# A change to a kernel

A Trainium2 kernel in raw Bass. Each change is traced through the code before it is run; then its result is given, and at the end why.

## The kernel

This version passes the check below. Parts that the changes do not touch are left out, as marked.

~~~python
from contextlib import ExitStack
import concourse.bass as bass
from concourse import mybir
HIGH_ON_ACT, LOW_ON_DVE = (1, 3, 5, 7), (0, 3, 6)
F32 = mybir.dt.float32
F16 = mybir.dt.float16
BF16 = mybir.dt.bfloat16
I32 = mybir.dt.int32
ALU = mybir.AluOpType
ACT = mybir.ActivationFunctionType
AXIS = mybir.AxisListType
P = 128
RMAX = bass.bass_isa.ReduceOp.max
EPS = 1e-5
ROUND = 1.5 * 2.0 ** 23
MASKED = -1e30
FP8_STEP = 1.5 * 2.0 ** 20
FP8_MIN_NORMAL = 2.0 ** -6
class Step:
    def __init__(self, sem):
        self.sem, self.value = sem, 0
class Program:
    def __init__(self, nc, ctx):
        self.nc, self.ctx, self.steps = nc, ctx, {}
        self.queues = {e: [] for e in ("sync", "scalar", "vector", "gpsimd", "tensor")}
    def step(self, name):
        if name not in self.steps:
            self.steps[name] = Step(self.ctx.enter_context(self.nc.semaphore(name)))
        return self.steps[name]
    def put(self, engine, build, after=(), done=None, by=1):
        step = self.step(done) if done else None
        self.queues[engine].append((list(after), build, step, by))
        if step is None:
            return None
        step.value += by
        return (step, step.value)
    def load(self, queue, out, in_, after=(), done=None):
        eng = {"sync": self.nc.sync, "scalar": self.nc.scalar, "gpsimd": self.nc.gpsimd}[queue]
        return self.put(queue, lambda: eng.dma_start(out, in_), after, done, 16)
    def emit(self, block):
        for engine, queue in self.queues.items():
            def run(eng, queue=queue):
                waited = {}
                for after, build, step, by in queue:
# ... lines 45 to 54 left out
                    if step is not None:
                        made.then_inc(step.sem, by)
            {"sync": block.sync, "scalar": block.scalar, "vector": block.vector,
             "gpsimd": block.gpsimd, "tensor": block.tensor}[engine](run)
class Ring:
    def __init__(self, tiles):
        self.tiles, self.free, self.at = tiles, [[] for _ in tiles], 0
    def take(self):
        i = self.at % len(self.tiles)
        self.at += 1
        waits, self.free[i] = self.free[i], []
        return i, self.tiles[i], waits
    def release(self, i, *tokens):
        self.free[i] += [t for t in tokens if t is not None]
def decoder_kernel(nc, x, skip, ctx_in, w_qkv, w_proj, k_turned, w_gate, w_up, w_down,
                   gate_scale, up_scale, down_scale, x1_dram, wq8_dram, out, parts=3):
    V, S, G, T = nc.vector, nc.scalar, nc.gpsimd, nc.tensor
    B, N, C = x.shape
    HEADS, D = 16, C // 16
    CB = C // P
    NT = N // P
    M_HEADS, M_POS = k_turned.shape[0], N // k_turned.shape[0]
    INNER = w_gate.shape[1]
    IB = INNER // P
    SCORE_SCALE = float(D) ** -0.5
    with ExitStack() as ctx:
        prog = Program(nc, ctx)
        put, load = prog.put, prog.load
        def sb(where, name, shape, dt):
            return where.enter_context(nc.sbuf_tensor(name, shape, dt))
        def pb(where, name, shape, dt):
            return where.enter_context(nc.psum_tensor(name, shape, dt))
# ... lines 87 to 91 left out
        PIECE = 512
# ... lines 93 to 117 left out
        z = put("gpsimd", lambda: G.affine_select(
            out=pick[:], in_=pick[:], compare_op=ALU.is_ge, fill=0.0, base=0,
            pattern=[[-3, HEADS], [0, P]], channel_multiplier=1), [z], "const")
        part1_const = put("gpsimd", lambda: G.affine_select(
            out=pick[:], in_=pick[:], compare_op=ALU.is_ge, fill=0.0, base=2,
            pattern=[[3, HEADS], [0, P]], channel_multiplier=-1), [z], "const")
        x_ring = Ring([q(f"x_sb{i}", [P, NT, C], F32) for i in range(6)])
        stats = q("stats", [P, NT, 6], F32)
        small = [q(f"small{i}", [P, 24], F32) for i in range(2)]
        xn = q("xn", [P, NT, C], F32)
        xq = q("xq", [P, NT, C], BF16)
        xqT = Ring([q(f"xqT{i}", [P, CB, N], BF16) for i in range(2)])
        diag = q("diag", [P, NT, P], F32)
        cbc = Ring([q(f"cbc{i}", [P, N], F32) for i in range(2)])
        state = {}
        hold = {"s1": [], "s0": [], "st0": [], "st1": [], "pv": [], "xn": [], "xq": [], "diag": [], "rest": [],
                "mparts": [], "o_sb": [], "oq": [], "oqT": [], "osmall": [], "stats": [], "sm0": [], "sm1": []}
        def normalise(b):
            st = state[b] = {}
            xi, xs, fr = x_ring.take()
            st["x"] = (xi, xs)
            view = x[b].rearrange("(t p) c -> p t c", p=P)
            got = st["x_in"] = load("sync", xs[:], view, fr, f"x_in{xi}")
            yield
            sm = small[b % 2]
            key = f"sm{b % 2}"
            mean, var = sm[:, 0:2 * NT:2], sm[:, 1:2 * NT:2]
            rstd, shift, am, inv, c = (sm[:, 4 + 2 * j:6 + 2 * j] for j in range(5))
            for t in range(NT):
                a = put("vector", lambda t=t: V.bn_stats(stats[:, t, :], xs[:, t, :]), [got] + hold["stats"], "ln")
                a = put("vector", lambda t=t: V.bn_aggr(sm[:, 2 * t:2 * t + 2], stats[:, t, :]), [a] + hold[key], "ln")
            hold["stats"] = [a]
            a = put("vector", lambda: V.tensor_scalar(rstd, var, EPS, None, ALU.add), [a], "ln")
            r = put("gpsimd", lambda: G.tensor_tensor(rstd, rstd, minus_half[:, 0:NT], ALU.pow), [a, const_ready], "rstd")
            yield
            a = put("vector", lambda: V.scalar_tensor_tensor(out=shift, in0=mean, scalar=-1.0, in1=rstd,
                                                             op0=ALU.mult, op1=ALU.mult), [r], "ln")
            for t in range(NT):
                n = put("scalar", lambda t=t: S.activation(
                    xn[:, t, :], xs[:, t, :], ACT.Identity, bias=shift[:, t:t + 1], scale=rstd[:, t:t + 1]),
                    [a] + hold["xn"], "xn")
# ... lines 159 to 171 left out
            for t in range(NT):
                dg = put("gpsimd", lambda t=t: G.tensor_scalar(diag[:, t, :], ident[:], c[:, t:t + 1], 0.0, ALU.mult, ALU.add),
                         [a] + hold["diag"], "diag")
            hold[key] = [n]
            yield
            qz = put("vector", lambda: V.tensor_scalar(xq[:], xn[:], ROUND, None, ALU.subtract), [n] + hold["xq"], "xq")
            hold["xn"] = [qz]
            mi, bank, fr = misc.take()
            for t in range(NT):
                tr = put("tensor", lambda t=t, bank=bank: T.matmul(
                    bank[:, t * P:(t + 1) * P], ones[:], diag[:, t, :], start=True, stop=True),
                    [dg] + fr, "cbc_pe" if t == NT - 1 else None)
            hold["diag"] = [tr]
            ci, cc, fr = cbc.take()
# ... lines 186 to 191 left out
            for cb in range(CB):
                for t in range(NT):
                    last = cb == CB - 1 and t == NT - 1
                    tr = put("tensor", lambda cb=cb, t=t, bb=bb: T.transpose(
                        bb[:, cb, t * P:(t + 1) * P], xq[:, t, cb * P:(cb + 1) * P], ident_b[:]),
                        [qz, const_ready] + fr, "xqT_pe" if last else None)
            hold["xq"] = [tr]
            ti, tt, fr = xqT.take()
            e = put("scalar", lambda tt=tt, bb=bb: S.activation(tt[:], bb, ACT.Copy), [tr] + fr, "xqT")
            misc.release(mi, e)
            st["xqT"] = (ti, tt, e)
            yield
        def drain(gen):
            for _ in gen:
                pass
        WB = 4
        with ExitStack() as prep:
# ... lines 209 to 234 left out
            for i in range(4):
# ... lines 236 to 244 left out
                for ob in range(WB):
# ... lines 246 to 254 left out
                    e = put("scalar", lambda dst=dst, o0=o0, src=src: S.activation(
                        dst[:, :, o0:o0 + P], src, ACT.Copy), [tr], "wT")
                    misc.release(mi, e)
                tern.release(ti, tr)
            weights_ready = e
        qkt = Ring([q(f"qkt{i}", [P, 2, N], F32) for i in range(2)])
        GQ = C // P
        R = P // D
        qkhl = Ring([q(f"qkhl{i}", [P, 2, 2, GQ, N], F16) for i in range(2)])
        packs = Ring([q(f"pack{i}", [P, 2, R, GQ, N], F16) for i in range(3)])
        v32 = Ring([q(f"v32{i}", [P, C], F32) for i in range(2)])
        VW = 2 * D + 1
        vhl = Ring([q(f"vhl{i}", [P, NT, HEADS, VW], F16) for i in range(3)])
        negmax = Ring([q(f"negmax{i}", [P, NT, HEADS], F32) for i in range(2)])
        rest = q("rest", [P, NT, HEADS], F32)
        mparts = q("mparts", [P, NT, P], BF16)
        nmT = Ring([q(f"nmT{i}", [P, N], BF16) for i in range(2)])
        pT = Ring([q(f"pT{i}", [P, 6, P], F32) for i in range(2)])
        pH = Ring([q(f"pH{i}", [P, 6, P], F16) for i in range(2)])
        pL = Ring([q(f"pL{i}", [P, 6, P], F16) for i in range(2)])
        oraw = Ring([q(f"oraw{i}", [P, NT, HEADS, VW], F32) for i in range(2)])
        o_sb = q("o_sb", [P, NT, HEADS, D], F32)
        oq = q("oq", [P, NT, C], BF16)
        oqT = q("oqT", [P, CB, N], BF16)
        osmall = q("osmall", [P, 3 * NT + NT * HEADS], F32)
        attn_banks = part1.enter_context(ExitStack())
        s_n1 = pb(attn_banks, "s_n1", [P, 2, N], F32)
        s_n0 = pb(attn_banks, "s_n0", [P, 512], F32)
        st_diag = pb(attn_banks, "st_diag", [P, 4, P], F32)
        st_off = pb(attn_banks, "st_off", [P, 4, P], F32)
        pv = pb(attn_banks, "pv", [P, 512], F32)
# ... lines 286 to 288 left out
        def project(b):
            st = state[b]
            ti, xT, xT_ready = st["xqT"]
            ci, cc, cc_ready = st["cbc"]
            hi_i, hl, hl_free = qkhl.take()
            pi, pack, pk_free = packs.take()
            st["pack"] = (pi, pack)
            packed = []
            c = st["c"]
            per = GQ // 2
            def multiply(g2):
                mi, bank, fr = misc.take()
                qk, g0 = g2 // per, (g2 % per) * 2
                for g in range(2):
                    o0 = qk * C + (g0 + g) * P
                    for cb in range(CB):
                        mm = put("tensor", lambda g=g, o0=o0, cb=cb: T.matmul(
                            bank[:, g * N:(g + 1) * N], wqkvT[:, cb, o0:o0 + P], xT[:, cb, :],
                            start=cb == 0, stop=cb == CB - 1), [xT_ready, weights_ready] + fr,
                            "qk_pe" if g == 1 and cb == CB - 1 else None)
                return mi, bank, mm
            def scaled(mi, bank, mm):
                ki, kt, fr = qkt.take()
                a = put("vector", lambda: V.tensor_tensor(
                    kt[:], bank[:].rearrange("p (g n) -> p g n", g=2), cc[:].unsqueeze(1).broadcast_to([P, 2, N]),
                    ALU.mult), [mm, cc_ready] + fr, "qk_scaled")
                misc.release(mi, a)
                return ki, kt, a
            def split_pack(g2, ki, kt, a):
                qk, g0 = g2 // per, (g2 % per) * 2
                h = put("scalar", lambda: S.activation(hl[:, 0, qk, g0:g0 + 2, :], kt[:], ACT.Copy),
                        [a] + hl_free, "qk_high")
                lo = put("gpsimd", lambda: G.tensor_tensor(
                    hl[:, 1, qk, g0:g0 + 2, :], kt[:], hl[:, 0, qk, g0:g0 + 2, :], ALU.subtract),
                    [h] + hl_free, "qk_low")
                qkt.release(ki, lo, h)
                if g2 % per == per - 1:
                    for j in range(4):
                        part = j // 2 if qk == 0 else j % 2
                        for r in range(R):
                            got = load("sync", pack[j * D:(j + 1) * D, qk, r, :, :],
                                       hl[r * D:(r + 1) * D, part, qk, :, :],
                                       [h, lo] + pk_free, f"packed{qk}_{pi}")
                    packed.append(got)
            vi, vt, v_free = vhl.take()
            def multiply_v(t):
                mi, bank, fr = misc.take()
                for cb in range(CB):
                    mm = put("tensor", lambda cb=cb: T.matmul(
                        bank[:], xT[:, cb, t * P:(t + 1) * P], wqkvT[:, cb, 2 * C:3 * C],
                        start=cb == 0, stop=cb == CB - 1), [xT_ready] + fr, "v_pe" if cb == CB - 1 else None)
                return mi, bank, mm
            def scaled_v(t, mi, bank, mm):
                wi, vf, fr = v32.take()
                a = put("scalar", lambda: S.activation(vf[:], bank[:], ACT.Copy, scale=c[:, t:t + 1]),
                        [mm, st["c_ready"]] + fr, "v_scaled")
                misc.release(mi, a)
                return wi, vf, a
            def split_v(t, wi, vf, a):
                vf3 = vf[:].rearrange("p (h d) -> p h d", h=HEADS)
                h = put("vector", lambda: V.tensor_copy(vt[:, t, :, 0:D], vf3), [a] + v_free, "v_high")
                lo = put("gpsimd", lambda: G.tensor_tensor(
                    vt[:, t, :, D:2 * D], vf3, vt[:, t, :, 0:D], ALU.subtract), [h] + v_free, "v_low")
                v32.release(wi, lo, h)
                return lo
            m = multiply(0)
            yield
            kt = scaled(*m)
            m = multiply(1)
            yield
            for g2 in range(2, 2 * per + 1):
                split_pack(g2 - 2, *kt)
                kt = scaled(*m)
                m = multiply(g2) if g2 < 2 * per else multiply_v(0)
                yield
            split_pack(2 * per - 1, *kt)
            qkhl.release(hi_i, *packed)
            cbc.release(ci, kt[2])
            st["packed"] = packed
            v0 = scaled_v(0, *m)
            m = multiply_v(1)
            xqT.release(ti, m[2])
            yield
            split_v(0, *v0)
            v1 = scaled_v(1, *m)
            hold[f"sm{b % 2}"].append(v1[2])
            yield
            st["v"] = (vi, vt, split_v(1, *v1))
            yield
        def head_at(h):
            return h % R, h // R
        def row_max(b, p):
            st = state[b]
            pi, pack = st["pack"]
            if p == 0:
                st["negmax"] = negmax.take()
            nm, nm_free = st["negmax"][1], st["negmax"][2]
            for hh in range(2):
                r, g = head_at(2 * p + hh)
                put("tensor", lambda hh=hh, r=r, g=g: T.matmul(
                    s_n1[:, hh, :], pack[:, 0, r, g, P:N], pack[:, 1, r, g, :], start=True, stop=False),
                    st["packed"] + hold["s1"])
                a1 = put("tensor", lambda hh=hh: T.matmul(
                    s_n1[:, hh, P:N], ident_b[:], mask[:], start=False, stop=True), [part1_const],
                    "s_pe" if hh else None)
            for hh in range(2):
                r, g = head_at(2 * p + hh)
                put("tensor", lambda hh=hh, r=r, g=g: T.matmul(
                    s_n0[:, hh * P:(hh + 1) * P], pack[:, 0, r, g, 0:P], pack[:, 1, r, g, 0:P], start=True, stop=False),
                    hold["s0"])
                a0 = put("tensor", lambda hh=hh: T.matmul(
                    s_n0[:, hh * P:(hh + 1) * P], ident_b[:], mask[:], start=False, stop=True), [],
                    "s_pe" if hh else None)
            st[("s", p)] = (a1, a0)
        def take_max(b, p):
            st = state[b]
            nm, nm_free = st["negmax"][1], st["negmax"][2]
            a1, a0 = st[("s", p)]
            m1 = put("vector", lambda: V.tensor_reduce(out=nm[:, 1, 2 * p:2 * p + 2], in_=s_n1[:], op=ALU.max,
                                                       axis=AXIS.X, negate=True), [a1] + nm_free, "max")
            m0 = put("vector", lambda: V.tensor_reduce(
                out=nm[:, 0, 2 * p:2 * p + 2], in_=s_n0[:, 0:2 * P].rearrange("p (h n) -> p h n", h=2), op=ALU.max,
                axis=AXIS.X, negate=True), [a0], "max")
            hold["s1"], hold["s0"] = [m1], [m0]
            st["max_done"] = m0
        def max_rows(b):
            st = state[b]
            ni, nm, _ = st["negmax"]
            cols = mparts[:, :, 0:3 * HEADS].rearrange("p t (h j) -> p t h j", j=3)
            a = put("vector", lambda: V.tensor_copy(cols[:, :, :, 0], nm[:]), [st["max_done"], set_once] + hold["mparts"], "mpart")
            a = put("vector", lambda: V.tensor_tensor(rest[:], nm[:], cols[:, :, :, 0], ALU.subtract), [a], "mpart")
            negmax.release(ni, a)
            a = put("vector", lambda: V.tensor_copy(cols[:, :, :, 1], rest[:]), [a], "mpart")
            a = put("vector", lambda: V.tensor_tensor(cols[:, :, :, 2], rest[:], cols[:, :, :, 1], ALU.subtract), [a], "mpart")
            yield
            mi, bank, fr = misc.take()
            bb = bank[:].bitcast(BF16)
            for t in range(NT):
                tr = put("tensor", lambda t=t, bb=bb: T.transpose(bb[:, t * P:(t + 1) * P], mparts[:, t, :], ident_b[:]),
                         [a] + fr, "mT_pe" if t == NT - 1 else None)
            hold["mparts"] = [tr]
            ni, nt, fr = nmT.take()
            e = put("scalar", lambda nt=nt, bb=bb: S.activation(nt[:], bb[:, 0:N], ACT.Copy), [tr] + fr, "mT")
            misc.release(mi, e)
            st["nmT"] = (ni, nt, e)
            yield
        def probabilities(b, p):
            st = state[b]
            pi, pack = st["pack"]
            ni, nt, nt_ready = st["nmT"]
            def score_block(bank, at, h, key, query, free):
                r, g = head_at(h)
                keys, queries = slice(key * P, (key + 1) * P), slice(query * P, (query + 1) * P)
                put("tensor", lambda: T.matmul(bank[:, at, :], pack[:, 1, r, g, keys], pack[:, 0, r, g, queries],
                                               start=True, stop=False), free)
                return put("tensor", lambda: T.matmul(bank[:, at, :], pick[:, h, :], nt[:, queries],
                                                      start=False, stop=True), [nt_ready], "st_pe")
            for hh in range(2):
                for tile in range(2):
                    a0 = score_block(st_diag, 2 * hh + tile, 2 * p + hh, tile, tile, hold["st0"])
            for hh in range(2):
                a1 = score_block(st_off, hh, 2 * p + hh, 0, 1, hold["st1"])
            ti, pt, fr = pT.take()
            e0 = put("scalar", lambda: S.activation(pt[:, 0:4, :], st_diag[:], ACT.Exp, scale=ws[:, 4:5]),
                     [a0, ws_ready] + fr, "exp")
            e1 = put("scalar", lambda: S.activation(pt[:, 4:6, :], st_off[:, 0:2, :], ACT.Exp, scale=ws[:, 4:5]),
                     [a1], "exp")
            hold["st0"], hold["st1"] = [e0], [e1]
            st[("e", p)] = (ti, pt, e0, e1)
            if p == HEADS // 2 - 1:
                packs.release(pi, a1)
                nmT.release(ni, a1)
        def causal(b, p):
            ti, pt, e0, e1 = state[b][("e", p)]
            m = put("gpsimd", lambda: G.affine_select(
                out=pt[:, 0:4, :], in_=pt[:, 0:4, :], compare_op=ALU.is_ge, fill=0.0, base=0,
                pattern=[[0, 4], [1, P]], channel_multiplier=-1), [e0], "causal")
            state[b][("m", p)] = m
        def split(b, p):
            ti, pt, e0, e1 = state[b][("e", p)]
            m = state[b][("m", p)]
            hi_i, ph, fr_h = pH.take()
            lo_i, pl, fr_l = pL.take()
            if p in HIGH_ON_ACT:
                h = put("scalar", lambda: S.activation(ph[:], pt[:], ACT.Copy), [m, e1] + fr_h, "p_high_act")
            else:
                h = put("vector", lambda: V.tensor_copy(ph[:], pt[:]), [m, e1] + fr_h, "p_high")
            if p in LOW_ON_DVE:
                lo = put("vector", lambda: V.tensor_tensor(pl[:], pt[:], ph[:], ALU.subtract), [h] + fr_l, "p_low_dve")
            else:
                lo = put("gpsimd", lambda: G.tensor_tensor(pl[:], pt[:], ph[:], ALU.subtract), [h] + fr_l, "p_low")
            pT.release(ti, h, lo)
            state[b][("p", p)] = (hi_i, ph, lo_i, pl, h, lo)
        def weigh(b, p):
            st = state[b]
            hi_i, ph, lo_i, pl, h_ready, lo_ready = st[("p", p)]
            vi, vt, v_ready = st["v"]
            if p == 0:
                st["oraw"] = oraw.take()
            ow, ow_free = st["oraw"][1], st["oraw"][2]
            acc = pv[:, 0:NT * 2 * VW].rearrange("p (t h w) -> p t h w", t=NT, h=2)
            first = True
            for t in range(NT):
                for hh in range(2):
                    terms = [(src, mt) for mt in range(t + 1) for src in (ph, pl)]
                    for n, (src, mt) in enumerate(terms):
                        block = 2 * hh + t if mt == t else 4 + hh
                        last = t == NT - 1 and hh == 1 and n == len(terms) - 1
                        mm = put("tensor", lambda t=t, hh=hh, src=src, mt=mt, block=block, n=n, k=len(terms): T.matmul(
                            acc[:, t, hh, :], src[:, block, :], vt[:, mt, 2 * p + hh, :],
                            start=n == 0, stop=n == k - 1),
                            ([h_ready, lo_ready, v_ready] + hold["pv"]) if first else [], "pv_pe" if last else None)
                        first = False
            e = put("scalar", lambda: S.activation(ow[:, :, 2 * p:2 * p + 2, :], acc, ACT.Copy), [mm] + ow_free, "pv_out")
            hold["pv"] = [e]
            pH.release(hi_i, mm)
            pL.release(lo_i, mm)
            if p == HEADS // 2 - 1:
                vhl.release(vi, mm)
                st["weighed"] = e
        def finish(b):
            st = state[b]
            oi, ow, _ = st["oraw"]
            done = st["weighed"]
            xi, xs = st["x"]
            am, inv, c2 = (osmall[:, NT * j:NT * (j + 1)] for j in range(3))
            rl = osmall[:, 3 * NT:3 * NT + NT * HEADS].rearrange("p (t h) -> p t h", t=NT)
            a = put("vector", lambda: V.reciprocal(rl, ow[:, :, :, 2 * D]), [done] + hold["osmall"], "o")
            o = put("gpsimd", lambda: G.tensor_tensor(o_sb[:], ow[:, :, :, 0:D], ow[:, :, :, D:2 * D], ALU.add),
                    [done] + hold["o_sb"], "o_sum")
            oraw.release(oi, a, o)
            yield
            a = put("vector", lambda: V.tensor_tensor(
                o_sb[:], o_sb[:], rl.unsqueeze(3).broadcast_to([P, NT, HEADS, D]), ALU.mult), [a, o], "o")
            flat = o_sb[:].rearrange("p t h d -> p t (h d)")
            a = put("vector", lambda: V.tensor_reduce(out=am, in_=flat, op=ALU.max, axis=AXIS.X,
                                                      apply_absolute_value=True), [a], "o")
            a = put("vector", lambda: V.tensor_scalar(am, am, ws[:, 0:1], EPS, ALU.mult, ALU.max), [a], "o")
            a = put("vector", lambda: V.reciprocal(inv, am), [a], "o")
            a = put("vector", lambda: V.tensor_scalar(inv, inv, 127.0, ws[:, 0:1], ALU.mult, ALU.mult), [a], "o")
            a = put("vector", lambda: V.tensor_scalar(c2, am, 1.0 / 127.0, ws[:, 2:3], ALU.mult, ALU.mult), [a], "o")
            yield
            for t in range(NT):
                n = put("scalar", lambda t=t: S.activation(
                    flat[:, t, :], flat[:, t, :], ACT.Copy, bias=ROUND, scale=inv[:, t:t + 1]), [a], "o_round")
            yield
            qz = put("vector", lambda: V.tensor_scalar(oq[:], flat, ROUND, None, ALU.subtract), [n] + hold["oq"], "oq")
            hold["o_sb"] = [qz]
            yield
            mi, bank, fr = misc.take()
            bb = bank[:].bitcast(BF16).rearrange("p (c n) -> p c n", c=CB)
            for cb in range(CB):
                for t in range(NT):
                    last = cb == CB - 1 and t == NT - 1
                    tr = put("tensor", lambda cb=cb, t=t, bb=bb: T.transpose(
                        bb[:, cb, t * P:(t + 1) * P], oq[:, t, cb * P:(cb + 1) * P], ident_b[:]),
                        [qz] + fr, "oqT_pe" if last else None)
            hold["oq"] = [tr]
            e = put("scalar", lambda bb=bb: S.activation(oqT[:], bb, ACT.Copy), [tr] + hold["oqT"], "oqT")
            misc.release(mi, e)
            yield
            for t in range(NT):
                mi, bank, fr = misc.take()
                for cb in range(CB):
                    mm = put("tensor", lambda t=t, cb=cb, bank=bank: T.matmul(
                        bank[:], oqT[:, cb, t * P:(t + 1) * P], wprojT[:, cb, :],
                        start=cb == 0, stop=cb == CB - 1), [e] + fr, "proj_pe" if cb == CB - 1 else None)
                yield
                a = put("vector", lambda t=t, bank=bank: V.scalar_tensor_tensor(
                    out=xs[:, t, :], in0=bank[:], scalar=c2[:, t:t + 1], in1=xs[:, t, :],
                    op0=ALU.mult, op1=ALU.add), [mm, st["ln_done"], st["x_in"]], "x1")
                misc.release(mi, a)
            hold["oqT"] = [mm]
            hold["osmall"] = [a, n]
            stored = load("sync", x1_dram[b * N:(b + 1) * N, :].rearrange("(t p) c -> p t c", p=P), xs[:], [a],
                          f"x1_out{xi}")
            x_ring.release(xi, stored)
            x1_stored[xi] = stored
            del state[b]
        x1_stored = {}
        fw_raw = Ring([q(f"fw_raw{i}", [P, PIECE], F32) for i in range(2)])
# ... lines 570 to 574 left out
        def ffn_weight_pieces():
            sources = []
            for m, w in ((0, w_gate), (1, w_up)):
                for cb in range(CB):
                    for o in range(INNER // PIECE):
                        sources.append((m, cb * (INNER // PIECE) + o, w[cb * P:(cb + 1) * P, o * PIECE:(o + 1) * PIECE]))
            for ib in range(IB):
                sources.append((2, ib, w_down[ib * P:(ib + 1) * P, :]))
            for m, n, src in sources:
                ri, raw, fr = fw_raw.take()
                got = load("sync", raw[:], src, fr, f"fw_in{ri}")
                yield
                pi, pw, fr = fw_pow.take()
                oi, wo, fo = fw_out.take()
                a = put("vector", lambda raw=raw, pw=pw: V.tensor_scalar(
                    pw[:].bitcast(I32), raw[:].bitcast(I32), 0x7F800000, None, ALU.bitwise_and), [got] + fr, "fw")
                a = put("vector", lambda pw=pw: V.tensor_scalar(pw[:], pw[:], FP8_MIN_NORMAL, FP8_STEP, ALU.max, ALU.mult),
                        [a], "fw")
                a = put("gpsimd", lambda raw=raw, pw=pw: G.tensor_tensor(raw[:], raw[:], pw[:], ALU.add), [a], "fw_add")
                a = put("gpsimd", lambda raw=raw, pw=pw, wo=wo: G.tensor_tensor(wo[:], raw[:], pw[:], ALU.subtract),
                        [a] + fo, "fw_add")
                fw_raw.release(ri, a)
                fw_pow.release(pi, a)
                r = None
                if m < 2:
                    r = put("vector", lambda wo=wo, m=m, n=n: V.tensor_reduce(
                        out=wmax[:, m, n:n + 1], in_=wo[:], op=ALU.max, axis=AXIS.X, apply_absolute_value=True),
                        [a], "fw_max")
                    fw_stored["max"] = r
                stored = load("sync", wq8_dram[m, n], wo[:], [a], f"fw_out{oi}")
                fw_out.release(oi, stored, r)
                fw_stored[oi] = stored
                yield
            yield
        PAIRS = HEADS // 2
        PROB, SPLIT, WEIGH = PAIRS + 2, PAIRS + 3, PAIRS + 4
        NORM_AT, PROJECT_AT = -2 * PAIRS, -PAIRS
        weights = ffn_weight_pieces()
        drain(project(0))
        running = []
        for t in range(PROJECT_AT, B * PAIRS + WEIGH + PAIRS + 2):
            def pair(lag):
                return divmod(t - lag, PAIRS) if 0 <= t - lag < B * PAIRS else None
            b, at = divmod(t - NORM_AT, PAIRS)
            if at == 0 and 2 <= b < B:
                running.append(normalise(b))
            b, at = divmod(t - PROJECT_AT, PAIRS)
            if at == 0 and 1 <= b < B:
                running.append(project(b))
            b, at = divmod(t - WEIGH - PAIRS, PAIRS)
            if at == 0 and 0 <= b < B:
                running.append(finish(b))
            if pair(1):
                take_max(*pair(1))
            if pair(SPLIT):
                split(*pair(SPLIT))
            if pair(PAIRS) and pair(PAIRS)[1] == 0:
                running.append(max_rows(pair(PAIRS)[0]))
            if pair(PROB):
                probabilities(*pair(PROB))
            if pair(WEIGH):
                weigh(*pair(WEIGH))
            running = [gen for gen in running if next(gen, "end") != "end"]
            if t >= PAIRS:
                next(weights, None)
            if pair(0):
                row_max(*pair(0))
            if pair(PROB):
                causal(*pair(PROB))
        assert not running
        drain(weights)
        if parts == 1:
            final += list(x1_stored.values()) + list(fw_stored.values())
# ... lines 648 to 652 left out
        if parts > 1:
            q = lambda *a: sb(ctx, *a)
            misc.tiles.pop(), misc.free.pop()
            GROUP = 4
            MT = B * M_POS
            L = C
            LB = L // P
            HALF = MT * M_POS // 2
            HB = B // 2
# ... lines 662 to 693 left out
            GN = GROUP * P
# ... lines 695 to 819 left out
            def mix(h):
# ... lines 821 to 823 left out
                oi, oT, o_free = oT_ring.take()
                def weigh_sum(yi, y, lb, half, mm):
                    zi, zt, fr = z_ring.take()
                    cols_ = slice(half * HB * M_POS, (half + 1) * HB * M_POS)
# ... lines 828 to 923 left out
            def feed_up(gi):
                gst = groups[gi]
                def fuse(ib, gi_, gb, g_ok, ui, ub, u_ok):
# ... lines 927 to 936 left out
                    return ib, fi, ft, f
                def split(ib, fi, ft, f):
                    h = put("scalar", lambda: S.activation(fuH[:, ib, :], ft[:], ACT.Copy), [f] + hold["fu"], "f_fh")
                    lo = put("gpsimd", lambda: G.tensor_tensor(fuL[:, ib, :], ft[:], fuH[:, ib, :], ALU.subtract),
                             [h] + hold["fu"], "f_fl")
                    fu.release(fi, h, lo)
                    return [h, lo]
# ... lines 944 to 1023 left out
_INS = ["x", "fside_S2_0", "ctx_2048", "L0_attn_w_qkv", "L0_attn_w_proj", "L0_xattn_k", "L0_ffn_gate_w",
        "L0_ffn_up_w", "L0_ffn_down_w", "L0_ffn_gate_scale", "L0_ffn_up_scale", "L0_ffn_down_scale"]
def kernel(**inputs):
# ... lines 1027 to 1031 left out
    for name in _INS:
# ... lines 1033 to 1036 left out
        args.append(nc.dram_tensor(f"in_{name}", a.shape, mybir.dt.from_np(a.dtype), kind="ExternalInput").ap())
    b, n, c = inputs["x"].shape
    inner = inputs["L0_ffn_gate_w"].shape[1]
    x1 = nc.dram_tensor("x1_scratch", (b * n, c), F32, kind="Internal").ap()
    wq8 = nc.dram_tensor("wq8_scratch", (3, c * inner // (P * 512), P, 512), F16, kind="Internal").ap()
    out = nc.dram_tensor("out_y", (b, n, c), F32, kind="ExternalOutput").ap()
# ... lines 1043 to 1046 left out
~~~

## The check

Each version is built for the chip and then run in the instruction-level simulator with its race detector on. The run must end, and the outputs must be finite and agree with the reference within bounds. A version can fail by a data race, a semaphore race, a deadlock, NaN or inf, wrong values, a read of memory that it has not written, or a refusal by the build. The simulator fills memory that was never written with NaN and refuses most reads of bytes that still belong to an earlier tile. The race detector takes semaphore waits and drains, with what follows from them, as order. Queue order serves between TensorE's matmuls and transposes, except in the row-tile case below; on another engine it does not order a compute instruction's write after an earlier compute instruction's read, whatever the distance. It also counts as data races, when nothing orders them, two engines on one PSUM bank and 32-partition quadrant, reads included; two matmuls from different row tiles of one tiling mode into one bank and quadrant; and two Pool instructions in which different Q7 cores both read or both write the same 16 partitions, the cores being counted from each operand's start partition. A wait on an engine's compute instruction covers its earlier compute instructions. Most reads of SBUF or PSUM bytes last written under another tensor's name are refused, padding included.

## Change 1, to the kernel above

~~~diff
--- before.py
+++ after.py
@@ -1,7 +1,6 @@
 from contextlib import ExitStack
 import concourse.bass as bass
 from concourse import mybir
-HIGH_ON_ACT, LOW_ON_DVE = (1, 3, 5, 7), (0, 3, 6)
 F32 = mybir.dt.float32
 F16 = mybir.dt.float16
 BF16 = mybir.dt.bfloat16
@@ -16,6 +15,8 @@
 MASKED = -1e30
 FP8_STEP = 1.5 * 2.0 ** 20
 FP8_MIN_NORMAL = 2.0 ** -6
+LAGS = (1, 2, 3, 4, 5)
+HIGH_ON_ACT, LOW_ON_DVE = (1, 3, 5, 7), (0, 3, 6)
 class Step:
     def __init__(self, sem):
         self.sem, self.value = sem, 0
@@ -121,9 +122,10 @@
         part1_const = put("gpsimd", lambda: G.affine_select(
             out=pick[:], in_=pick[:], compare_op=ALU.is_ge, fill=0.0, base=2,
             pattern=[[3, HEADS], [0, P]], channel_multiplier=-1), [z], "const")
-        x_ring = Ring([q(f"x_sb{i}", [P, NT, C], F32) for i in range(6)])
+        X_TILES = 7
+        x_ring = Ring([q(f"x_sb{i}", [P, NT, C], F32) for i in range(X_TILES)])
         stats = q("stats", [P, NT, 6], F32)
-        small = [q(f"small{i}", [P, 24], F32) for i in range(2)]
+        small = [q(f"small{i}", [P, 24], F32) for i in range(3)]
         xn = q("xn", [P, NT, C], F32)
         xq = q("xq", [P, NT, C], BF16)
         xqT = Ring([q(f"xqT{i}", [P, CB, N], BF16) for i in range(2)])
@@ -131,7 +133,7 @@
         cbc = Ring([q(f"cbc{i}", [P, N], F32) for i in range(2)])
         state = {}
         hold = {"s1": [], "s0": [], "st0": [], "st1": [], "pv": [], "xn": [], "xq": [], "diag": [], "rest": [],
-                "mparts": [], "o_sb": [], "oq": [], "oqT": [], "osmall": [], "stats": [], "sm0": [], "sm1": []}
+                "mparts": [], "o_sb": [], "oq": [], "oqT": [], "osmall": [], "stats": [], "sm0": [], "sm1": [], "sm2": []}
         def normalise(b):
             st = state[b] = {}
             xi, xs, fr = x_ring.take()
@@ -139,8 +141,8 @@
             view = x[b].rearrange("(t p) c -> p t c", p=P)
             got = st["x_in"] = load("sync", xs[:], view, fr, f"x_in{xi}")
             yield
-            sm = small[b % 2]
-            key = f"sm{b % 2}"
+            sm = small[b % 3]
+            key = f"sm{b % 3}"
             mean, var = sm[:, 0:2 * NT:2], sm[:, 1:2 * NT:2]
             rstd, shift, am, inv, c = (sm[:, 4 + 2 * j:6 + 2 * j] for j in range(5))
             for t in range(NT):
@@ -148,10 +150,12 @@
                 a = put("vector", lambda t=t: V.bn_aggr(sm[:, 2 * t:2 * t + 2], stats[:, t, :]), [a] + hold[key], "ln")
             hold["stats"] = [a]
             a = put("vector", lambda: V.tensor_scalar(rstd, var, EPS, None, ALU.add), [a], "ln")
+            yield
             r = put("gpsimd", lambda: G.tensor_tensor(rstd, rstd, minus_half[:, 0:NT], ALU.pow), [a, const_ready], "rstd")
             yield
             a = put("vector", lambda: V.scalar_tensor_tensor(out=shift, in0=mean, scalar=-1.0, in1=rstd,
                                                              op0=ALU.mult, op1=ALU.mult), [r], "ln")
+            yield
             for t in range(NT):
                 n = put("scalar", lambda t=t: S.activation(
                     xn[:, t, :], xs[:, t, :], ACT.Identity, bias=shift[:, t:t + 1], scale=rstd[:, t:t + 1]),
@@ -176,6 +180,7 @@
             yield
             qz = put("vector", lambda: V.tensor_scalar(xq[:], xn[:], ROUND, None, ALU.subtract), [n] + hold["xq"], "xq")
             hold["xn"] = [qz]
+            yield
             mi, bank, fr = misc.take()
             for t in range(NT):
                 tr = put("tensor", lambda t=t, bank=bank: T.matmul(
@@ -197,6 +202,7 @@
                         [qz, const_ready] + fr, "xqT_pe" if last else None)
             hold["xq"] = [tr]
             ti, tt, fr = xqT.take()
+            yield
             e = put("scalar", lambda tt=tt, bb=bb: S.activation(tt[:], bb, ACT.Copy), [tr] + fr, "xqT")
             misc.release(mi, e)
             st["xqT"] = (ti, tt, e)
@@ -257,7 +263,7 @@
                     misc.release(mi, e)
                 tern.release(ti, tr)
             weights_ready = e
-        qkt = Ring([q(f"qkt{i}", [P, 2, N], F32) for i in range(2)])
+        qkt = Ring([q(f"qkt{i}", [P, 2, N], F32) for i in range(3)])
         GQ = C // P
         R = P // D
         qkhl = Ring([q(f"qkhl{i}", [P, 2, 2, GQ, N], F16) for i in range(2)])
@@ -269,8 +275,8 @@
         rest = q("rest", [P, NT, HEADS], F32)
         mparts = q("mparts", [P, NT, P], BF16)
         nmT = Ring([q(f"nmT{i}", [P, N], BF16) for i in range(2)])
-        pT = Ring([q(f"pT{i}", [P, 6, P], F32) for i in range(2)])
-        pH = Ring([q(f"pH{i}", [P, 6, P], F16) for i in range(2)])
+        pT = Ring([q(f"pT{i}", [P, 6, P], F32) for i in range(3)])
+        pH = Ring([q(f"pH{i}", [P, 6, P], F16) for i in range(3)])
         pL = Ring([q(f"pL{i}", [P, 6, P], F16) for i in range(2)])
         oraw = Ring([q(f"oraw{i}", [P, NT, HEADS, VW], F32) for i in range(2)])
         o_sb = q("o_sb", [P, NT, HEADS, D], F32)
@@ -314,10 +320,13 @@
                     ALU.mult), [mm, cc_ready] + fr, "qk_scaled")
                 misc.release(mi, a)
                 return ki, kt, a
-            def split_pack(g2, ki, kt, a):
+            def high(g2, ki, kt, a):
                 qk, g0 = g2 // per, (g2 % per) * 2
-                h = put("scalar", lambda: S.activation(hl[:, 0, qk, g0:g0 + 2, :], kt[:], ACT.Copy),
-                        [a] + hl_free, "qk_high")
+                st[("qk", g2)] = put("scalar", lambda: S.activation(hl[:, 0, qk, g0:g0 + 2, :], kt[:], ACT.Copy),
+                                     [a] + hl_free, "qk_high")
+            def low_pack(g2, ki, kt, a):
+                qk, g0 = g2 // per, (g2 % per) * 2
+                h = st.pop(("qk", g2))
                 lo = put("gpsimd", lambda: G.tensor_tensor(
                     hl[:, 1, qk, g0:g0 + 2, :], kt[:], hl[:, 0, qk, g0:g0 + 2, :], ALU.subtract),
                     [h] + hl_free, "qk_low")
@@ -351,27 +360,31 @@
                     vt[:, t, :, D:2 * D], vf3, vt[:, t, :, 0:D], ALU.subtract), [h] + v_free, "v_low")
                 v32.release(wi, lo, h)
                 return lo
-            m = multiply(0)
-            yield
-            kt = scaled(*m)
-            m = multiply(1)
-            yield
-            for g2 in range(2, 2 * per + 1):
-                split_pack(g2 - 2, *kt)
-                kt = scaled(*m)
-                m = multiply(g2) if g2 < 2 * per else multiply_v(0)
-                yield
-            split_pack(2 * per - 1, *kt)
+            made, kts = {}, {}
+            for step in range(2 * per + 3):
+                if step >= 3:
+                    low_pack(step - 3, *kts.pop(step - 3))
+                if step >= 2 and step - 2 < 2 * per:
+                    high(step - 2, *kts[step - 2])
+                if step >= 1 and step - 1 < 2 * per:
+                    kts[step - 1] = scaled(*made.pop(step - 1))
+                    last_scaled = kts[step - 1][2]
+                if step < 2 * per:
+                    made[step] = multiply(step)
+                elif step == 2 * per:
+                    m = multiply_v(0)
+                elif step == 2 * per + 1:
+                    v0 = scaled_v(0, *m)
+                    m = multiply_v(1)
+                    xqT.release(ti, m[2])
+                else:
+                    v1 = scaled_v(1, *m)
+                yield
             qkhl.release(hi_i, *packed)
-            cbc.release(ci, kt[2])
+            cbc.release(ci, last_scaled)
             st["packed"] = packed
-            v0 = scaled_v(0, *m)
-            m = multiply_v(1)
-            xqT.release(ti, m[2])
-            yield
+            hold[f"sm{b % 3}"].append(v1[2])
             split_v(0, *v0)
-            v1 = scaled_v(1, *m)
-            hold[f"sm{b % 2}"].append(v1[2])
             yield
             st["v"] = (vi, vt, split_v(1, *v1))
             yield
@@ -448,31 +461,38 @@
                     a0 = score_block(st_diag, 2 * hh + tile, 2 * p + hh, tile, tile, hold["st0"])
             for hh in range(2):
                 a1 = score_block(st_off, hh, 2 * p + hh, 0, 1, hold["st1"])
+            st[("st", p)] = (a0, a1)
+            if p == HEADS // 2 - 1:
+                packs.release(pi, a1)
+                nmT.release(ni, a1)
+        def exponentials(b, p):
+            a0, a1 = state[b][("st", p)]
             ti, pt, fr = pT.take()
             e0 = put("scalar", lambda: S.activation(pt[:, 0:4, :], st_diag[:], ACT.Exp, scale=ws[:, 4:5]),
                      [a0, ws_ready] + fr, "exp")
             e1 = put("scalar", lambda: S.activation(pt[:, 4:6, :], st_off[:, 0:2, :], ACT.Exp, scale=ws[:, 4:5]),
                      [a1], "exp")
             hold["st0"], hold["st1"] = [e0], [e1]
-            st[("e", p)] = (ti, pt, e0, e1)
-            if p == HEADS // 2 - 1:
-                packs.release(pi, a1)
-                nmT.release(ni, a1)
+            state[b][("e", p)] = (ti, pt, e0, e1)
         def causal(b, p):
             ti, pt, e0, e1 = state[b][("e", p)]
             m = put("gpsimd", lambda: G.affine_select(
                 out=pt[:, 0:4, :], in_=pt[:, 0:4, :], compare_op=ALU.is_ge, fill=0.0, base=0,
                 pattern=[[0, 4], [1, P]], channel_multiplier=-1), [e0], "causal")
             state[b][("m", p)] = m
-        def split(b, p):
+        def high_part(b, p):
             ti, pt, e0, e1 = state[b][("e", p)]
             m = state[b][("m", p)]
             hi_i, ph, fr_h = pH.take()
-            lo_i, pl, fr_l = pL.take()
             if p in HIGH_ON_ACT:
                 h = put("scalar", lambda: S.activation(ph[:], pt[:], ACT.Copy), [m, e1] + fr_h, "p_high_act")
             else:
                 h = put("vector", lambda: V.tensor_copy(ph[:], pt[:]), [m, e1] + fr_h, "p_high")
+            state[b][("h", p)] = (hi_i, ph, h)
+        def low_part(b, p):
+            ti, pt, e0, e1 = state[b][("e", p)]
+            hi_i, ph, h = state[b][("h", p)]
+            lo_i, pl, fr_l = pL.take()
             if p in LOW_ON_DVE:
                 lo = put("vector", lambda: V.tensor_tensor(pl[:], pt[:], ph[:], ALU.subtract), [h] + fr_l, "p_low_dve")
             else:
@@ -499,13 +519,19 @@
                             start=n == 0, stop=n == k - 1),
                             ([h_ready, lo_ready, v_ready] + hold["pv"]) if first else [], "pv_pe" if last else None)
                         first = False
-            e = put("scalar", lambda: S.activation(ow[:, :, 2 * p:2 * p + 2, :], acc, ACT.Copy), [mm] + ow_free, "pv_out")
-            hold["pv"] = [e]
+            st["pv"] = mm
             pH.release(hi_i, mm)
             pL.release(lo_i, mm)
             if p == HEADS // 2 - 1:
                 vhl.release(vi, mm)
-                st["weighed"] = e
+        def weighed(b, p):
+            st = state[b]
+            ow, ow_free = st["oraw"][1], st["oraw"][2]
+            acc = pv[:, 0:NT * 2 * VW].rearrange("p (t h w) -> p t h w", t=NT, h=2)
+            e = put("scalar", lambda: S.activation(ow[:, :, 2 * p:2 * p + 2, :], acc, ACT.Copy),
+                    [st["pv"]] + ow_free, "pv_out")
+            hold["pv"] = [e]
+            st["weighed"] = e
         def finish(b):
             st = state[b]
             oi, ow, _ = st["oraw"]
@@ -514,12 +540,14 @@
             am, inv, c2 = (osmall[:, NT * j:NT * (j + 1)] for j in range(3))
             rl = osmall[:, 3 * NT:3 * NT + NT * HEADS].rearrange("p (t h) -> p t h", t=NT)
             a = put("vector", lambda: V.reciprocal(rl, ow[:, :, :, 2 * D]), [done] + hold["osmall"], "o")
-            o = put("gpsimd", lambda: G.tensor_tensor(o_sb[:], ow[:, :, :, 0:D], ow[:, :, :, D:2 * D], ALU.add),
-                    [done] + hold["o_sb"], "o_sum")
+            for t in range(NT):
+                o = put("gpsimd", lambda t=t: G.tensor_tensor(o_sb[:, t], ow[:, t, :, 0:D], ow[:, t, :, D:2 * D], ALU.add),
+                        [done] + hold["o_sb"], "o_sum")
+                yield
             oraw.release(oi, a, o)
-            yield
             a = put("vector", lambda: V.tensor_tensor(
                 o_sb[:], o_sb[:], rl.unsqueeze(3).broadcast_to([P, NT, HEADS, D]), ALU.mult), [a, o], "o")
+            yield
             flat = o_sb[:].rearrange("p t h d -> p t (h d)")
             a = put("vector", lambda: V.tensor_reduce(out=am, in_=flat, op=ALU.max, axis=AXIS.X,
                                                       apply_absolute_value=True), [a], "o")
@@ -544,6 +572,7 @@
                         bb[:, cb, t * P:(t + 1) * P], oq[:, t, cb * P:(cb + 1) * P], ident_b[:]),
                         [qz] + fr, "oqT_pe" if last else None)
             hold["oq"] = [tr]
+            yield
             e = put("scalar", lambda bb=bb: S.activation(oqT[:], bb, ACT.Copy), [tr] + hold["oqT"], "oqT")
             misc.release(mi, e)
             yield
@@ -607,40 +636,40 @@
                 yield
             yield
         PAIRS = HEADS // 2
-        PROB, SPLIT, WEIGH = PAIRS + 2, PAIRS + 3, PAIRS + 4
-        NORM_AT, PROJECT_AT = -2 * PAIRS, -PAIRS
+        PROB = PAIRS + 2
+        EXP, HIGH, LOW, WEIGH, WEIGHED = (PROB + i for i in LAGS)
+        FINISH = WEIGHED + PAIRS
+        NORM_AT, PROJECT_AT = -2 * PAIRS - 4, -PAIRS - 2
         weights = ffn_weight_pieces()
-        drain(project(0))
         running = []
-        for t in range(PROJECT_AT, B * PAIRS + WEIGH + PAIRS + 2):
-            def pair(lag):
-                return divmod(t - lag, PAIRS) if 0 <= t - lag < B * PAIRS else None
+        for t in range(PROJECT_AT, B * PAIRS + FINISH + PAIRS + 4):
+            def stage(work, lag):
+                if 0 <= t - lag < B * PAIRS:
+                    work(*divmod(t - lag, PAIRS))
             b, at = divmod(t - NORM_AT, PAIRS)
             if at == 0 and 2 <= b < B:
                 running.append(normalise(b))
             b, at = divmod(t - PROJECT_AT, PAIRS)
-            if at == 0 and 1 <= b < B:
+            if at == 0 and 0 <= b < B:
                 running.append(project(b))
-            b, at = divmod(t - WEIGH - PAIRS, PAIRS)
+            b, at = divmod(t - FINISH, PAIRS)
             if at == 0 and 0 <= b < B:
                 running.append(finish(b))
-            if pair(1):
-                take_max(*pair(1))
-            if pair(SPLIT):
-                split(*pair(SPLIT))
-            if pair(PAIRS) and pair(PAIRS)[1] == 0:
-                running.append(max_rows(pair(PAIRS)[0]))
-            if pair(PROB):
-                probabilities(*pair(PROB))
-            if pair(WEIGH):
-                weigh(*pair(WEIGH))
+            b, at = divmod(t - PAIRS, PAIRS)
+            if at == 0 and 0 <= b < B:
+                running.append(max_rows(b))
+            stage(take_max, 1)
+            stage(exponentials, EXP)
+            stage(low_part, LOW)
+            stage(causal, EXP)
+            stage(weighed, WEIGHED)
+            stage(high_part, HIGH)
+            stage(weigh, WEIGH)
+            stage(row_max, 0)
             running = [gen for gen in running if next(gen, "end") != "end"]
             if t >= PAIRS:
                 next(weights, None)
-            if pair(0):
-                row_max(*pair(0))
-            if pair(PROB):
-                causal(*pair(PROB))
+            stage(probabilities, PROB)
         assert not running
         drain(weights)
         if parts == 1:
~~~

### Trace

1. Hunks in order.
- `LAGS` is added.
- `x_ring` goes from 6 to 7 tiles and `small` from 2 to 3, with keys `sm0`..`sm2`.
- `normalise` gets four more yields.
- `qkt`, `pT` and `pH` go from 2 to 3 slots. `packs` and `vhl` keep 3, `pL` keeps 2.
- `split_pack` becomes `high` and `low_pack`, and the loop of `project` is rewritten.
- `probabilities` loses its exps to `exponentials`, `split` becomes `high_part`/`low_part`, and `weigh` loses its evacuation to `weighed`.
- `finish` splits the sum by `t` and gets yields.
- The lags and the tick order change. `project(0)` is no longer drained beforehand.

2. Constants. `pack[j * D:(j + 1) * D]` with j up to 3 gives D=32, C=512, GQ=4, R=4, per=2. A `[P, 512]` bank with two N halves gives N=256, NT=2. PAIRS=8, PROB=10, EXP=11, HIGH=12, LOW=13, WEIGH=14, WEIGHED=15, FINISH=23. `project(b)` starts at tick 8b-10, `normalise(b)` at 8b-20.

3. Do `row_max` inputs exist in time? `project` runs steps 0..6 at ticks 8b-10..8b-4, then sets `st["packed"]` at 8b-3. `row_max(b, 0)` runs at 8b. For b=0 this is -3 against 0. Closed by `st["packed"] = packed`.

4. Is `xqT` ready at 8b-10? Visible calls place it at call 8 plus the unseen yields. Up to three unseen yields fit. Part of `normalise` is left out, so this stays undecided.

5. Pair rings, with k the global pair. `exponentials(k)` at k+11 takes the `pT` slot of k-3, released by `low_part` at k+10. `high_part(k)` at k+12 takes the slot released by `weigh(k-3)` at k+11. `low_part(k)` at k+13 takes the `pL` slot of k-2, released at k+12. All three releases precede their takes.

6. Score and pv banks. `exponentials(k-1)` is queued before `probabilities(k)` in a tick, so `hold["st0"]` and `hold["st1"]` hold the right tokens. `weighed` precedes `weigh`, so `hold["pv"]` does as well.

7. `small`: `bn_aggr` of b is at 8b-19. The token `v1[2]` of b-3 is appended at 8b-27. Closed by `hold[f"sm{b % 3}"].append(v1[2])`.

8. `qkt`: `scaled(s)` runs at step s+1, while `low_pack(s-3)` releases at step s. Closed. `finish`: `c2` of b+1 is written after the multiply of its third call, which is queued on VectorE after the last `x1` of b. The chain waits on that multiply, and a wait covers earlier instructions. Closed.

9. Does `packs` free its slot in time? `pi, pack, pk_free = packs.take()` runs at 8b-10. The release for b-3 is in `probabilities(b-3, 7)`, at 10+8(b-3)+7 = 8b-7, after the take. So `pk_free` lacks it, because `take` swaps in a new list. In the earlier code the take (8b-8) also came before the release (8b-7), yet the pack load waited through `multiply(1)`, whose matmuls were queued after those of `probabilities` at 8b-7. Now `multiply(1)` is at 8b-9. The load of `pack[:, 0]` at step 4 (8b-6) waits on `h` and `lo` of g2=1. `lo` is behind `causal(b-3, 7)` on GpSimd, which waits on `e0` and hence on `a0` of `st_diag`. The `st_off` matmuls come after `a0` and read the same pack; only `e1` waits on `a1`. No printed wait orders them before the load: a suspected DMA write against a TensorE read.

10. The same question for `vhl`, also three slots. Its take is at 8b-10. The reader `weigh(b-3, 7)` is at 14+8(b-3)+7 = 8b-3, and `vhl.release(vi, mm)` stands there, seven ticks after the take. So `v_free` for b=3 is empty. `split_v(0, *v0)` also runs at tick 8b-3, in `running`, and writes `vt[:, 0, :, 0:D]` on VectorE.

11. What does that write wait on? `[a] + v_free`, where `a` is `v_scaled` for t=0, queued at 8b-5. It waits on `v_pe` of `multiply_v(0)` from 8b-6. Those matmuls stand ahead of `weigh(b-3, 5)` to `weigh(b-3, 7)` in the TensorE queue, so they give no cover. Take b=3: `v_free` is empty, the write is at tick 21, and `weigh(0, 7)` is also at tick 21 with `vt` of slot 0.

12. Could earlier VectorE waits cover it? At tick 8b-3, `low_part` is pair 8b-16, p=0, on VectorE. Its `fr_l` holds the mm of pair 8b-18, which is p=6. `take_max` waits on `row_max` from 8b-4, also before p=7. `high_part` with p=1 is on ScalarE. All stop short of p=7, pair 8b-17. A copy in the unseen part of `normalise(b+1)` might wait on a later matmul, but for b=B-1 no such generator exists.

13. The earlier code for comparison: `weigh(b-3, 7)` was at 12+7+8b-24 = 8b-5, and `multiply_v(0)` came at 8b-4, behind it. The `v_scaled` wait therefore covered the reads. That indirect cover is lost with the two extra lags on WEIGH and the earlier project start. The Trainium skill's architecture overview says the engines run in parallel and synchronize only through semaphores, so tick order is no help.

14. Must B reach 4? B is not printed. Six x tiles in the passing code, raised to 7 here, suggest more than four batches. With B of 4 or more the slot is reused.

15. `misc`: the five attention tensors fill five banks, which leaves at most three. In `project`, each bank is released before the next take one tick later. The `normalise` bank is now held over a yield. Its tick depends on unseen yields; with none, its second take could reach a bank of `project` before its release. Undecided.

16. Space grows by 4096+96+2048+3072+1536 = 10848 bytes per partition. The total cannot be formed.

17. Weighing. The `vhl` fault comes first in certainty: the VectorE write of `v_high` (and the GpSimd `v_low`) and the TensorE reads of `weigh(b-3, 7)` touch one buffer with nothing ordering them. The pack load against the `st_off` matmuls is a second pair of the same kind. Overwritten values might follow, but the unordered accesses are what the detector should report. The forecast is a data race in SBUF.

Verdict before the run: it fails with a data race (chance of passing: 5 in 100).

### Result

The version failed with a data race.

~~~text
RaceCondition: Single-core race (core 0)
WRITE(pack0) without proper synchronization with prior op READ(pack0) which is PE instruction #546, but this WRITE is only synchronized with PE instructions through #545. The current op is SDMA packets on HWDGE queue of SP (qSPDynamicHW) engines 0,1,2,3,4,5,6,7,8,9,10,11,12,13,14,15 (#117 on engine 0).
Prior Instruction I-11406 :  PE Matmult wait:S[exp]>=14 out=[dt.float32@st_off_set:[[512, 128], [1, 128]]] in=[dt.float16@pack0_set+2944:[[8192, 128], [1, 128]], dt.float16@pack0_set+6912:[[8192, 128], [1, 128]]] start_tensor_calc=True stop_tensor_calc=False tile_size=(128, 128) tile_position=(0, 0) 
Current Instruction I-189 :  SP DMACopy out=[dt.float16@pack0_set+2048:[[8192, 32], [1, 1024]]] in=[dt.float16@qkhl1_set+262144:[[4096, 32], [1, 1024]]] queue=qSPDynamicHW mode=Copy oob_is_err=True cce_op=AluOpType.bypass single_packet=False ant_dge_precooked=False  update:S[packed0_0]+=16
~~~

## Trying a fix

Trace step 9 found this: PE instruction #546 is the `st_off` read of `pack0`, and the SP load of `pack[:, 0]`, counted by `packed0_0`, is covered only through #545. Steps 10 to 13 give the same early take for `vhl`; both takes move to first use.

~~~diff
--- before.py
+++ after.py
@@ -298,6 +298,4 @@
             ci, cc, cc_ready = st["cbc"]
             hi_i, hl, hl_free = qkhl.take()
-            pi, pack, pk_free = packs.take()
-            st["pack"] = (pi, pack)
             packed = []
             c = st["c"]
@@ -333,4 +331,8 @@
                 qkt.release(ki, lo, h)
                 if g2 % per == per - 1:
+                    if qk == 0:
+                        st["pack_slot"] = packs.take()
+                        st["pack"] = st["pack_slot"][:2]
+                    pi, pack, pk_free = st["pack_slot"]
                     for j in range(4):
                         part = j // 2 if qk == 0 else j % 2
@@ -340,5 +342,4 @@
                                        [h, lo] + pk_free, f"packed{qk}_{pi}")
                     packed.append(got)
-            vi, vt, v_free = vhl.take()
             def multiply_v(t):
                 mi, bank, fr = misc.take()
@@ -385,4 +386,5 @@
             st["packed"] = packed
             hold[f"sm{b % 3}"].append(v1[2])
+            vi, vt, v_free = vhl.take()
             split_v(0, *v0)
             yield
~~~

The pack take falls at 8b-6, after the release at 8b-7, so the loads wait on `a1`. The `vhl` take falls at 8b-3, where `stage(weigh, WEIGH)` precedes `running`, so `v_free` holds the last `mm`. Both waits name work queued earlier, so no cycle arises, and no space is added. The main risk is the `misc` bank that `normalise` now holds over a yield, whose tick rests on left-out lines. Chance of passing: 72 in 100.

The patched version passed the check.

The run bears out the pack repair: the race is gone and none follows. The `vhl` hunk passed only together with it, so no run tests it alone, and the patched version was not run on a chip. The patch cures the fault: both takes now receive the tokens of the last readers. The lags and yields of the change stay and no tile is added; what is given up is writing those tiles before the readers end.

## Why change 1 failed

A token protects a tile only if it is released before `take` hands the slot on, by the code of `Ring`. The Trainium skill's architecture overview says that engines synchronize only through semaphores. Before the change, `multiply(1)` stood behind the `st_off` matmuls on TensorE, and the load waited on its result. The change queues `multiply(1)` at tick 8b-9, ahead of the `st_off` matmuls of tick 8b-7, and leaves the take before the release. A chip would be exposed too, since the DMA may overwrite a pack still being read.

The trace in hindsight. The trace's forecast was right, and step 9 decided it.

Step 17 misranks the two pairs in "The `vhl` fault comes first in certainty": the run reports the pack pair, which for batch 3 is queued at tick 18 against 21.

Step 9 is false in "only `e1` waits on `a1`": `nmT.release(ni, a1)` also passes `a1` to the `mT` activation of batch b-1, at tick 8b+1, too late to help.

The `vhl` race recounts correctly for batch 3 (take at 14, `weigh(0, 7)` and `v_high` at 21). No run shows it; step 12 left the unseen part of `normalise` open only for batches before the last. The patched version takes `vhl` just before `split_v(0, *v0)`, after the release.

The result settles step 14: the slot is reused, so batch 3 exists. Steps 4 and 15 rested on left-out yields, and step 16's total stays unformed; the patched version passed with these parts unchanged.

To carry over. When a software pipeline is re-timed, compare for each ring the tick of `take` with the tick of the previous user's `release`; within one tick the order of the calls decides. Where `take` comes first, find which wait really covers the slot's last use, down to the single matmul.
